# A change to a kernel

A Trainium2 kernel in raw Bass. Each change is traced through the code before it is run; then its result is given, and at the end why.

## The inputs

The reference program's inputs, by name, type and shape:

~~~text
L0_attn_x: float32 [2, 1024, 256]
L0_attn_Wq: float32 [256, 256]
L0_attn_Wk: float32 [64, 256]
L0_attn_Wv: float32 [64, 256]
L0_attn_Wo: float32 [256, 256]
L0_attn_bo: float32 [256]
L0_attn_q_norm_w: float32 [16]
L0_attn_k_norm_w: float32 [16]
L0_ffn_ln_gamma: float32 [256]
L0_ffn_ln_beta: float32 [256]
L0_ffn_spline_bases: float32 [64, 4, 16]
L0_ffn_spline_slopes: float32 [64, 4, 16]
L0_ffn_output_scale: float32 [64]
~~~

## The kernel

This version passes the check below. Parts that the changes do not touch are left out, as marked.

~~~python
from contextlib import ExitStack
import concourse.bass as bass
from concourse import mybir
import numpy as np
P = 128
B, T, C = 2, 1024, 256
NTOK = B * T
NT = NTOK // P
TB = T // P
H, G = 16, 4
D = C // H
R = H // G
HG = H + G
SLOTS = P // D
QKW = (H + G) * D
PROJ = QKW + G * D
VW = 32
SOFT_CAP = 50.0
MASKED = float(np.exp(np.float64(-SOFT_CAP)))
SCORE_SCALE = 1.0 / (np.sqrt(D) * SOFT_CAP)
RMS_EPS = 1e-6
LN_EPS = 1e-5
TILES, SLICE, GRID, CLUSTERS = 64, 4, 16, 8
PER = TILES // CLUSTERS
FG = 4
NF = NT // FG
BIG = 3.0e38
UMAX = float(np.float32(1.0 - 1e-6))
RSQRT_MAGIC = 1597463007.0
PRING = 4
ORING = 4
UNITS = [(s, kb) for s in range(NT) for kb in range(s % TB + 1)]
NU = len(UNITS)
LAST = [max(u for u, (s, _) in enumerate(UNITS) if s == t) for t in range(NT)]
PLAN = {
    -1: [("norm_a", 0, 1), ("tables",), ("norm_a", 1, 3), ("norm_b", 0, 1), ("turn", 0, 1), ("norm_b", 1, 3), ("project", 0),
         ("rope_a", 0, 1), ("turn", 1, 1), ("project", 1), ("rope_b", 0, 1), ("slopes",), ("signs",), ("rope_a", 1, 1),
         ("turn", 2, 2), ("project", 2), ("rope_b", 1, 1)],
    0: [("norm_a", 4, 4), ("project", 3), ("rope_a", 2, 2)],
    1: [("norm_b", 4, 4), ("rope_b", 2, 2), ("turn", 4, 2)],
    2: [("project", 4)],
    3: [("project", 5), ("rope_a", 4, 2), ("rope_b", 4, 2), ("turn", 6, 2)],
    4: [("project", 6)],
    5: [("project", 7), ("rope_a", 6, 2), ("rope_b", 6, 2)],
    7: [("suffix", 0)],
    8: [("norm_a", 8, 4)],
    9: [("norm_b", 8, 4), ("turn", 8, 2)], 10: [("project", 8)], 11: [("project", 9), ("rope_a", 8, 2)],
    12: [("rope_b", 8, 2)],
    13: [("turn", 10, 2)], 14: [("project", 10), ("ffn_a", 0)], 15: [("project", 11), ("rope_a", 10, 2)],
    16: [("rope_b", 10, 2)],
    17: [("ffn_b", 0), ("norm_a", 12, 4)],
    18: [("norm_b", 12, 4), ("turn", 12, 2)], 19: [("project", 12)], 20: [("project", 13), ("rope_a", 12, 2)],
    21: [("rope_b", 12, 2)],
    22: [("turn", 14, 2)], 23: [("project", 14), ("ffn_c", 0)], 24: [("project", 15), ("rope_a", 14, 2)],
    25: [("rope_b", 14, 2)],
    26: [("suffix", 1), ("ffn_d", 0)], 27: [("ffn_a", 1)], 28: [("ffn_e", 0)],
    29: [("ffn_b", 1)], 31: [("ffn_c", 1)], 33: [("ffn_d", 1)], 35: [("ffn_e", 1), ("ffn_a", 2)],
    36: [("ffn_b", 2)], 38: [("ffn_c", 2)], 40: [("ffn_d", 2)], 42: [("ffn_e", 2), ("ffn_a", 3)],
    43: [("ffn_b", 3)], 45: [("ffn_c", 3)], 47: [("ffn_d", 3)], 49: [("ffn_e", 3)],
    50: [("extremes",)], 51: [("extremes_row",)], 52: [("ffn_grid",)],
}
def plan(u, *task):
    PLAN.setdefault(u, []).append(task)
for _f, _u in enumerate((6, 10, 27, 30)):
    plan(_u, "base", _f)
_free = 8
for _s in range(NT):
    _free = max(_free, LAST[_s] + 3)
    if _free + 2 < NU:
        for _k, _name in enumerate(("out_norm", "out_turn", "out_project")):
            plan(_free + _k, _name, _s)
        _free += 2
    else:
        for _name in ("out_norm", "out_turn", "out_project"):
            plan(NU + 1, _name, _s)
for _f, _u in ((3, 53), (0, 56), (1, 59), (2, 62)):
    plan(_u, "pick_turn", _f)
    plan(_u + 1, "pick", _f)
PLAN = {u: PLAN[u] for u in sorted(PLAN)}
TASKS = [t for ts in PLAN.values() for t in ts]
FRONT = ("turn", "project", "suffix")
BACK = ("signs", "out_norm", "out_turn", "out_project", "extremes", "extremes_row", "pick_turn", "pick")
FRONT_USES = [t for t in TASKS if t[0] in FRONT]
BACK_USES = [t for t in TASKS if t[0] in BACK]
STATS = [t for t in TASKS if t[0] in ("norm_a", "ffn_a")]
ROPES = [t for t in TASKS if t[0] == "rope_a"]
MVRING = 4
PICKS = [t[1] for t in TASKS if t[0] == "pick"]
EARLY_F = tuple(f for f in range(NF) if TASKS.index(("pick", f)) < TASKS.index(("out_project", FG * f)))
assert all(f in EARLY_F or TASKS.index(("pick", f)) > TASKS.index(("out_project", FG * f + FG - 1)) for f in range(NF))
V_GAMMA, V_BETA, V_BO, V_KEY, V_GRID = 0, C, 2 * C, 3 * C, 3 * C + TILES
V_ALL = 3 * C + TILES + GRID
def build(nc, x, wproj, wo, vectors, tables, wnorm, grid_rows, ident, out):
    f32, bf16, i32 = mybir.dt.float32, mybir.dt.bfloat16, mybir.dt.int32
    ALU = mybir.AluOpType
    ACT = mybir.ActivationFunctionType
    X = mybir.AxisListType.X
    ctx = ExitStack()
    with ctx:
        def sb(name, shape, dt=f32):
            return ctx.enter_context(nc.sbuf_tensor(name, shape, dt))
        def pb(name, shape, dt=f32):
            return ctx.enter_context(nc.psum_tensor(name, shape, dt))
        def sem(name):
            return ctx.enter_context(nc.semaphore(name))
        xs = sb("xs", [P, NT, C])
        xn = sb("xn", [P, NT, C])
        xf = xn
        xnT = sb("xnT", [P, 2, 2, P])
# ... lines 110 to 112 left out
        tab = sb("tab", [P, TB, 2, 2, D])
        tab_raw = sb("tab_raw", [P, TB, 2, D])
        wn = sb("wn", [P, 2, 2, D])
        rows = sb("rows", [TILES, 2 * SLICE * GRID + 1])
        idn = sb("idn", [P, P])
        masked = sb("masked", [P, P])
        raw = sb("raw", [P, 2, QKW])
        rot = sb("rot", [P, 2, 2, QKW])
        sq = sb("sq", [P, 2, QKW])
        tmp = sb("tmp", [P, 2, QKW])
        parts = sb("parts", [P, 3, 2, QKW], bf16)
        combos = sb("combos", [P, 2, HG, SLOTS, D], bf16)
        qT = sb("qT", [P, TB, H, P], bf16)
        kT = sb("kT", [P, NT, G, P], bf16)
        val = sb("val", [P, NT, G, VW])
        suffix = sb("suffix", [P, B, TB - 1, G, D + 1])
        probs = sb("probs", [P, PRING, H, P])
        oT = sb("oT", [P, ORING, G * P])
        osum = sb("osum", [P, H, D + 1])
        oinv = sb("oinv", [P, H])
        y = sb("y", [P, C])
        yT = sb("yT", [P, 2, P])
        stats = sb("stats", [P, FG, 6])
        mv = sb("mv", [P, MVRING, FG, 2])
        rstd = sb("rstd", [P, MVRING, FG])
        ssq = sb("ssq", [P, 2, 2 * HG])
        rms = sb("rms", [P, 2, 2 * HG])
        newton = sb("newton", [P, 4, 2 * HG])
# ... lines 141 to 169 left out
        front = pb("front", [P, 512])
# ... lines 171 to 177 left out
        xn_ready = sem("xn_ready")
        front_filled, front_read = sem("front_filled"), sem("front_read")
        back_filled, back_read = sem("back_filled"), sem("back_read")
        combos_ready = sem("combos_ready")
        turned = sem("turned")
        scores_ready, tanh_done, exp_done, mask_done, pv_done = (
            sem(n) for n in ("scores_ready", "tanh_done", "exp_done", "mask_done", "pv_done"))
        oacc_read = sem("oacc_read")
        dve_chain = sem("dve_chain")
        pool_chain = sem("pool_chain")
        stats_ready = sem("stats_ready")
        rstd_ready = sem("rstd_ready")
        sq_ready = sem("sq_ready")
        cos_ready = sem("cos_ready")
        ssq_ready = sem("ssq_ready")
        rms_ready = sem("rms_ready")
        normed2 = sem("normed2")
        xf_ready = sem("xf_ready")
        base_ready = sem("base_ready")
        signs_ready = sem("signs_ready")
        signed = sem("signed")
        choice_ready = sem("choice_ready")
        slice_ready = sem("slice_ready")
        lowb_ready = sem("lowb_ready")
        signs_rhs = sem("signs_rhs")
        osum_ready = sem("osum_ready")
        y_ready = sem("y_ready")
        delta_ready = sem("delta_ready")
        delta_added = sem("delta_added")
        out_done = sem("out_done")
        front_use, back_use = FRONT_USES.index, BACK_USES.index
        block = ctx.enter_context(nc.Block())
        @block.sync
        def _(sp):
            sp.dma_start(xs[:, 0:1], x[:, 0:1]).then_inc(x_in[0], 16)
            sp.dma_start(wproj_sb[:], wproj).then_inc(wproj_in, 16)
            sp.dma_start(xs[:, 1:2], x[:, 1:2]).then_inc(x_in[1], 16)
            for i in range(2, len(xchunks)):
                t0, n = xchunks[i]
                sp.dma_start(xs[:, t0:t0 + n], x[:, t0:t0 + n]).then_inc(x_in[i], 16)
            for t in range(NT):
                sp.wait_ge(combos_ready, t + 1)
                if t:
                    sp.wait_ge(turned, 32 * t)
                if t >= TB:
                    sp.wait_ge(scores_ready, LAST[t - TB] + 1)
                sp.dma_start_transpose(qT[:, t % TB], combos[:, t % 2, 0:H].rearrange("p h s d -> p (h s d)"))\
                    .then_inc(turned, 16)
# ... lines 226 to 229 left out
            for f in range(NF):
                if f not in EARLY_F:
                    sp.wait_ge(delta_added, PICKS.index(f) + 1)
                    sp.dma_start(out[:, FG * f:FG * f + FG], xs[:, FG * f:FG * f + FG]).then_inc(out_done, 16)
                    n_out += 1
# ... lines 235 to 241 left out
        def _(pool):
            nc.gpsimd.memset(masked[:], MASKED).then_inc(const_ready, 1)
            nc.gpsimd.memset(ones[:], 1.0).then_inc(const_ready, 1)
            nc.gpsimd.memset(val[:, :, :, D:VW], 0.0).then_inc(pool_chain, 1)
            pool.wait_ge(pool_chain, 1)
            nc.gpsimd.memset(val[:, :, :, D:D + 1], 1.0).then_inc(const_ready, 1)
            chain = [1]
            def link(ins):
                chain[0] += 1
                ins.then_inc(pool_chain, 1)
                pool.wait_ge(pool_chain, chain[0])
            def every(v0):
                return vec[:, v0:v0 + C].rearrange("p (o c) -> p o c", o=1).broadcast_to([P, FG, C])
            POOL = nc.gpsimd
            def rsqrt(v, n):
                g0, a, b = (newton[:, k, 0:n] for k in range(3))
                link(POOL.tensor_scalar(g0.bitcast(i32), v.bitcast(i32), -0.5, RSQRT_MAGIC, ALU.mult, ALU.add))
                for _ in range(3):
                    link(POOL.tensor_tensor(a, v, g0, ALU.mult))
                    link(POOL.tensor_tensor(b, a, g0, ALU.mult))
                    link(POOL.tensor_scalar(b, b, -0.5, 1.5, ALU.mult, ALU.add))
                    link(POOL.tensor_tensor(g0, b, g0, ALU.mult))
                return g0
            def variance(task):
                k, n = STATS.index(task), FG if task[0] == "ffn_a" else task[2]
                pool.wait_ge(stats_ready, k + 1)
                v = newton[:, 3, 0:n]
                link(POOL.tensor_scalar(v, mv[:, k % MVRING, 0:n, 1], LN_EPS, None, ALU.add))
                r = rsqrt(v, n)
                POOL.tensor_copy(rstd[:, k % MVRING, 0:n], r).then_inc(rstd_ready, 1)
            def head_rms(t0, n):
                k, m = ROPES.index(("rope_a", t0, n)), n * HG
                qk = raw[:, t0 % 2:t0 % 2 + n]
                pool.wait_ge(front_read, front_use(("project", t0 + n - 1)) + 1)
                if k:
                    pool.wait_ge(ssq_ready, k)
                POOL.tensor_tensor(sq[:, 0:n], qk, qk, ALU.mult).then_inc(sq_ready, 1)
                if k >= 2:
                    t1, n1 = ROPES[k - 2][1:]
                    pool.wait_ge(combos_ready, t1 + n1)
                if k == 0:
                    pool.wait_ge(tab_ready, 1)
                heads = qk.rearrange("p n (h d) -> p n h d", d=D)
                rv = rot[:, k % 2, 0:n].rearrange("p n (h d) -> p n h d", d=D)
                for i in range(n):
                    for w, (h0, h1) in enumerate(((0, H), (H, HG))):
                        cos = tab[:, t0 % TB + i, 0, w:w + 1, :].broadcast_to([P, h1 - h0, D])
                        last = POOL.tensor_tensor(rv[:, i, h0:h1], heads[:, i, h0:h1], cos, ALU.mult)
                last.then_inc(cos_ready, 1)
                pool.wait_ge(ssq_ready, k + 1)
                mean, r = newton[:, 3, 0:m], rms[:, k % 2, 0:m]
                link(POOL.tensor_scalar(mean, ssq[:, k % 2, 0:m], 1.0 / D, None, ALU.mult))
                g0 = rsqrt(mean, m)
                link(POOL.tensor_tensor(r, mean, g0, ALU.mult))
                POOL.tensor_scalar(r, r, RMS_EPS, None, ALU.add).then_inc(rms_ready, 1)
            for u in range(-1, NU + 2):
                if 1 <= u <= NU and UNITS[u - 1][1] == UNITS[u - 1][0] % TB:
                    pool.wait_ge(exp_done, u)
                    pr = probs[:, (u - 1) % PRING]
                    POOL.affine_select(out=pr, in_=pr, pattern=[[0, H], [1, P]], compare_op=ALU.is_ge,
                                       fill=MASKED, base=0, channel_multiplier=-1).then_inc(mask_done, 1)
                for task in PLAN.get(u, ()):
# ... lines 304 to 310 left out
                    elif kind == "base":
                        if f == 0:
                            pool.wait_ge(vec_in, 16)
                        pool.wait_ge(xn_ready, FG * f + FG)
                        link(POOL.tensor_tensor(xs[:, fs], xs[:, fs], xn[:, fs], ALU.add))
                        POOL.tensor_tensor(xs[:, fs], xs[:, fs], every(V_BO), ALU.add).then_inc(base_ready, 1)
                    elif kind == "ffn_b":
                        pool.wait_ge(normed2, f + 1)
                        link(POOL.tensor_tensor(xf[:, fs], xf[:, fs], every(V_GAMMA), ALU.mult))
                        POOL.tensor_tensor(xf[:, fs], xf[:, fs], every(V_BETA), ALU.add).then_inc(xf_ready, 1)
                    elif kind == "ffn_c":
                        pool.wait_ge(signs_ready, f + 1)
                        slopes = ss[:].rearrange("p (o t) j -> p o (t j)", o=1).broadcast_to([P, FG, C])
                        POOL.tensor_tensor(big[:], big[:], slopes, ALU.mult).then_inc(signed, 1)
                    elif kind == "ffn_d":
                        pool.wait_ge(choice_ready, f + 1)
                        POOL.tensor_tensor(big[:].rearrange("p n (t j) -> p (n t) j", j=SLICE),
                                           xf[:, fs].rearrange("p n (t j) -> p (n t) j", j=SLICE),
                                           chosen[:, fs].rearrange("p n (t o) -> p (n t) o", o=1)
                                           .broadcast_to([P, FG * TILES, SLICE]), ALU.mult).then_inc(slice_ready, 1)
                    elif kind == "out_norm":
                        s = task[1]
                        pool.wait_ge(osum_ready, s + 1)
                        ob = oinv[:].rearrange("p (h o) -> p h o", o=1).broadcast_to([P, H, D])
                        POOL.tensor_tensor(y[:].rearrange("p (h d) -> p h d", d=D), osum[:, :, 0:D], ob, ALU.mult)\
                            .then_inc(y_ready, 1)
                    elif kind == "pick":
                        pool.wait_ge(delta_ready, PICKS.index(f) + 1)
                        for i in range(FG):
                            ob = chosen[:, FG * f + i].rearrange("p (t o) -> p t o", o=1).broadcast_to([P, TILES, SLICE])
                            db = delta[:, i:i + 1].broadcast_to([P, TILES, SLICE])
                            last = POOL.tensor_tensor(big[:, i].rearrange("p (t j) -> p t j", j=SLICE), ob, db, ALU.mult)
                        link(last)
                        if f not in EARLY_F:
                            pool.wait_ge(back_read, back_use(("out_project", FG * f + FG - 1)) + 1)
                        POOL.tensor_tensor(xs[:, fs], xs[:, fs], big[:], ALU.add).then_inc(delta_added, 1)
        @block.scalar
        def _(act):
            act.dma_start(idn[:], ident).then_inc(ident_in, 16)
            act.dma_start(wn[:], wnorm).then_inc(wn_in, 16)
            act.dma_start(tab_raw[:], tables).then_inc(tab_in, 16)
            act.dma_start(vec[:], vectors).then_inc(vec_in, 16)
            act.dma_start(rows[:], grid_rows).then_inc(rows_in, 16)
# ... lines 354 to 364 left out
        def _(pe):
            def take_front(task):
                n = front_use(task)
                if n:
                    pe.wait_ge(front_read, n)
            def take_back(task):
                n = back_use(task)
                if n:
                    pe.wait_ge(back_read, n)
            def score(u):
                s, kb = UNITS[u]
                kt = s - s % TB + kb
                if kb == 0:
                    pe.wait_ge(turned, 32 * (s + 1))
                if u:
                    pe.wait_ge(tanh_done, u)
                for g in range(G):
                    last = nc.tensor.matmul(scores[:, R * g:R * g + R, :], kT[:, kt, g, :],
                                            qT[:, s % TB, R * g:R * g + R, :], start=True, stop=True)
                last.then_inc(scores_ready, 1)
            def value(u):
# ... lines 386 to 392 left out
                if u == 0:
                    pe.wait_ge(const_ready, 3)
                pe.wait_ge(front_read, front_use(("project", kt)) + 1)
                for g in range(G):
                    for r in range(R):
# ... lines 398 to 402 left out
            def do(task):
# ... lines 404 to 445 left out
                elif kind == "out_turn":
                    take_back(task)
                    pe.wait_ge(y_ready, task[1] + 1)
                    for c in range(2):
                        last = nc.tensor.transpose(back[:, P * c:P * c + P], y[:, P * c:P * c + P], idn[:])
# ... lines 451 to 484 left out
        def _(dve):
            chain = [0]
            def link(ins):
                chain[0] += 1
                ins.then_inc(dve_chain, 1)
                dve.wait_ge(dve_chain, chain[0])
            V = nc.vector
            def moments(src, t0, n, k):
                if k >= MVRING:
                    dve.wait_ge(rstd_ready, k - MVRING + 1)
                if k:
                    dve.wait_ge(stats_ready, k)
                for i in range(n):
                    last = V.bn_stats(stats[:, i], src[:, t0 + i])
                link(last)
                for i in range(n):
                    last = V.bn_aggr(mv[:, k % MVRING, i], stats[:, i])
                last.then_inc(stats_ready, 1)
            def center(src, dst, t0, n, k):
                dve.wait_ge(rstd_ready, k + 1)
                for i in range(n):
                    yield V.tensor_scalar(dst[:, t0 + i], src[:, t0 + i], mv[:, k % MVRING, i, 0:1],
                                          rstd[:, k % MVRING, i:i + 1], ALU.subtract, ALU.mult)
            def rope_a(t0, n):
                k, m, half = ROPES.index(("rope_a", t0, n)), n * HG, D // 2
                heads = raw[:, t0 % 2:t0 % 2 + n].rearrange("p n (h d) -> p n h d", d=D)
                tv = tmp[:, 0:n].rearrange("p n (h d) -> p n h d", d=D)
                for i in range(n):
                    for w, (h0, h1) in enumerate(((0, H), (H, HG))):
                        for lo, hi in ((0, half), (half, D)):
                            sin = tab[:, t0 % TB + i, 1, w:w + 1, lo:hi].broadcast_to([P, h1 - h0, half])
                            last = V.tensor_tensor(tv[:, i, h0:h1, lo:hi], heads[:, i, h0:h1, D - hi:D - lo], sin, ALU.mult)
                last.then_inc(dve_chain, 1)
                chain[0] += 1
                dve.wait_ge(sq_ready, k + 1)
                V.tensor_reduce(ssq[:, k % 2, 0:m], sq[:, 0:n].rearrange("p n (h d) -> p (n h) d", d=D), X, ALU.add)\
                    .then_inc(ssq_ready, 1)
                dve.wait_ge(dve_chain, chain[0])
                dve.wait_ge(cos_ready, k + 1)
                link(V.tensor_tensor(rot[:, k % 2, 0:n], rot[:, k % 2, 0:n], tmp[:, 0:n], ALU.add))
            def rope_b(t0, n):
                k, m = ROPES.index(("rope_a", t0, n)), n * HG
                dve.wait_ge(rms_ready, k + 1)
                inv, rr = ssq[:, k % 2, 0:m], rot[:, k % 2, 0:n]
                link(V.reciprocal(inv, rms[:, k % 2, 0:m]))
                rall = rr.rearrange("p n (h d) -> p (n h) d", d=D)
                link(V.tensor_tensor(rall, rall, inv.rearrange("p (h o) -> p h o", o=1).broadcast_to([P, m, D]), ALU.mult))
                p1, p2, p3 = (parts[:, j, 0:n] for j in range(3))
                def lay(j, q_slots, k_slots):
                    for i in range(n):
                        c = combos[:, (t0 + i) % 2]
                        for h0, h1, places in ((0, H, q_slots), (H, HG, k_slots)):
                            count = len(range(SLOTS)[places])
                            v = parts[:, j, i, D * h0:D * h1].rearrange("p (h o d) -> p h o d", o=1, d=D)
                            yield i, V.tensor_copy(c[:, h0:h1, places], v.broadcast_to([P, h1 - h0, count, D]))
                link(V.tensor_copy(p1, rr))
                V.tensor_tensor(rr, rr, p1, ALU.subtract).then_inc(dve_chain, 1)
                chain[0] += 1
                if t0 + n > 2:
                    dve.wait_ge(turned, 32 * (t0 + n - 2))
                for _ in lay(0, slice(0, 3), slice(0, 7, 3)):
                    pass
                dve.wait_ge(dve_chain, chain[0])
                link(V.tensor_copy(p2, rr))
                V.tensor_tensor(p3, rr, p2, ALU.subtract).then_inc(dve_chain, 1)
                chain[0] += 1
                for _ in lay(1, slice(3, 6), slice(1, 8, 3)):
                    pass
                dve.wait_ge(dve_chain, chain[0])
                for j, (i, ins) in enumerate(lay(2, slice(6, 8), slice(2, 6, 3))):
                    if j % 2:
                        ins.then_inc(combos_ready, 1)
            def ffn_choose(f):
                fs = slice(FG * f, FG * f + FG)
                dve.wait_ge(signed, f + 1)
                link(V.tensor_reduce(tsc[:].rearrange("p n t -> p (n t)"), big[:].rearrange("p n (t j) -> p (n t) j", j=SLICE), X, ALU.add))
                link(V.tensor_reduce(csc[:], tsc[:].rearrange("p n (c k) -> p (n c) k", k=PER), X, ALU.add))
                kc = vec[:, V_KEY:V_KEY + TILES].rearrange("p (o t) -> p o t", o=1).broadcast_to([P, FG, TILES])
                link(V.scalar_tensor_tensor(key[:], tsc[:], float(PER), kc, ALU.mult, ALU.add))
                k3 = key[:].rearrange("p n (c k) -> p (n c) k", k=PER)
                cb = csc[:].rearrange("p (c o) -> p c o", o=1).broadcast_to([P, FG * CLUSTERS, PER])
                link(V.scalar_tensor_tensor(k3, cb, float(PER * P), k3, ALU.mult, ALU.add))
                link(V.tensor_reduce(best[:], key[:], X, ALU.max))
                bb = best[:].rearrange("p (n o) -> p n o", o=1).broadcast_to([P, FG, TILES])
                V.tensor_tensor(chosen[:, fs], key[:], bb, ALU.is_equal).then_inc(choice_ready, 1)
            def ffn_extremes(f):
                fs = slice(FG * f, FG * f + FG)
                oh = chosen[:, fs]
                dve.wait_ge(slice_ready, f + 1)
# ... lines 574 to 588 left out
                if f:
                    ins = V.tensor_tensor(low[:], low[:], key[:, 0:2], ALU.min)
                    if f == NF - 1:
                        ins.then_inc(lowb_ready, 1)
                    else:
                        link(ins)
            def do(task):
# ... lines 596 to 600 left out
                if kind == "norm_a":
                    t0, n = task[1:]
                    for i, (c0, cn) in enumerate(xchunks):
                        if c0 < t0 + n and t0 < c0 + cn:
                            dve.wait_ge(x_in[i], 16)
                    moments(xs, t0, n, STATS.index(task))
                elif kind == "norm_b":
                    t0, n = task[1:]
                    for ins in center(xs, xn, t0, n, STATS.index(("norm_a", t0, n))):
                        ins.then_inc(xn_ready, 1)
                elif kind == "turn":
                    n = task[2]
                    V.tensor_copy(xnT[:, task[1] % 2:task[1] % 2 + n].rearrange("p i c t -> p (i c t)"), front[:, 0:C * n]).then_inc(front_read, 1)
                elif kind == "project":
                    t = task[1]
                    if t == 0:
                        dve.wait_ge(const_ready, 3)
                    V.tensor_copy(val[:, t, :, 0:D], front[:, QKW:PROJ].rearrange("p (g d) -> p g d", g=G))
                    V.tensor_copy(raw[:, t % 2], front[:, 0:QKW]).then_inc(front_read, 1)
                    dve.wait_ge(front_read, front_use(task) + 1)
                elif kind == "tables":
                    dve.wait_ge(wn_in, 16)
                    dve.wait_ge(tab_in, 16)
                    for k in range(2):
                        for w in range(2):
                            last = V.tensor_tensor(tab[:, :, k, w], tab_raw[:, :, k], wn[:, k, w:w + 1].broadcast_to([P, TB, D]), ALU.mult)
                    last.then_inc(tab_ready, 1)
                elif kind == "slopes":
                    dve.wait_ge(rows_in, 16)
                    half = SLICE * GRID
                    link(V.tensor_reduce(sgn[:], rows[:, half:2 * half].rearrange("k (j g) -> k j g", g=GRID), X, ALU.add))
                    link(V.tensor_scalar(sgn[:], sgn[:], 1.0 / GRID, None, ALU.mult))
                    link(V.tensor_scalar(sgn_ge[:], sgn[:], 0.0, -1.0, ALU.is_ge, ALU.add))
                    link(V.scalar_tensor_tensor(sgn[:], sgn[:], 0.0, sgn_ge[:], ALU.is_gt, ALU.add))
                    dve.wait_ge(ident_in, 16)
                    V.tensor_tensor(sdiag[:], idn[0:TILES, 0:TILES].rearrange("k (t o) -> k t o", o=1).broadcast_to([TILES, TILES, SLICE]),
                                    sgn[:].rearrange("k (o j) -> k o j", o=1).broadcast_to([TILES, TILES, SLICE]), ALU.mult).then_inc(signs_rhs, 1)
                    link(V.tensor_scalar(rows[:, 0:2 * half], rows[:, 0:2 * half], rows[:, 2 * half:2 * half + 1], None, ALU.mult))
                elif kind == "rope_a":
                    rope_a(*task[1:])
                elif kind == "rope_b":
                    rope_b(*task[1:])
                elif kind == "signs":
                    V.tensor_copy(ss[:].rearrange("p t j -> p (t j)"), back[:, 0:C]).then_inc(back_read, 1)
                elif kind == "suffix":
                    V.tensor_copy(suffix[:, task[1]].rearrange("p q g d -> p (q g d)"),
                                  front[:, 0:(TB - 1) * G * (D + 1)]).then_inc(front_read, 1)
                elif kind == "out_norm":
                    s = task[1]
                    b, qt = divmod(s, TB)
                    acc = back[:].rearrange("p (g r w) -> p g r w", g=G, w=VW)
                    dst = osum[:].rearrange("p (g r) d -> p g r d", g=G)
                    if s:
                        dve.wait_ge(y_ready, s)
                    if qt < TB - 1:
                        if qt == 0:
                            dve.wait_ge(front_read, front_use(("suffix", b)) + 1)
                        sfx = suffix[:, b, qt].rearrange("p g (o d) -> p g o d", o=1).broadcast_to([P, G, R, D + 1])
                        ins = V.tensor_tensor(dst, acc[:, :, :, 0:D + 1], sfx, ALU.add)
                    else:
                        ins = V.tensor_copy(dst, acc[:, :, :, 0:D + 1])
                    ins.then_inc(back_read, 1)
                    dve.wait_ge(back_read, back_use(task) + 1)
                    V.reciprocal(oinv[:], osum[:, :, D]).then_inc(osum_ready, 1)
                elif kind == "out_turn":
                    V.tensor_copy(yT[:].rearrange("p c t -> p (c t)"), back[:, 0:C]).then_inc(back_read, 1)
                elif kind == "out_project":
                    s = task[1]
                    dve.wait_ge(base_ready, s // FG + 1)
                    if s // FG in EARLY_F:
                        dve.wait_ge(delta_added, PICKS.index(s // FG) + 1)
                    V.tensor_tensor(xs[:, s], xs[:, s], back[:, 0:C], ALU.add).then_inc(back_read, 1)
                elif kind == "ffn_a":
                    f = task[1]
                    moments(xn, FG * f, FG, STATS.index(task))
                elif kind == "ffn_b":
                    f = task[1]
                    dve.wait_ge(base_ready, f + 1)
                    tile = next(t for t in FRONT_USES if t[0] == "turn" and t[1] + t[2] == FG * f + FG)
                    dve.wait_ge(front_filled, front_use(tile) + 1)
                    for i, ins in enumerate(center(xn, xf, FG * f, FG, STATS.index(("ffn_a", f)))):
                        if i == FG - 1:
                            ins.then_inc(normed2, 1)
                elif kind == "ffn_c":
                    f = task[1]
                    fs = slice(FG * f, FG * f + FG)
                    dve.wait_ge(xf_ready, f + 1)
                    link(V.tensor_scalar(big[:], xf[:, fs], 0.0, -1.0, ALU.is_ge, ALU.add))
                    V.scalar_tensor_tensor(big[:], xf[:, fs], 0.0, big[:], ALU.is_gt, ALU.add).then_inc(signs_ready, 1)
                elif kind == "ffn_d":
                    ffn_choose(task[1])
                elif kind == "ffn_e":
                    ffn_extremes(task[1])
                elif kind == "extremes":
                    link(V.tensor_reduce(lowc[:], back[:, 0:P], X, ALU.min))
                    V.tensor_scalar(lowb[:], masked[:], 0.0, lowc[:], ALU.mult, ALU.add).then_inc(back_read, 1)
                elif kind == "extremes_row":
                    V.tensor_copy(lowr[:].rearrange("p a t -> p (a t)"), back[:, 0:P]).then_inc(back_read, 1)
# ... lines 699 to 726 left out
                elif kind == "pick":
# ... lines 728 to 730 left out
                    if PICKS.index(f):
                        dve.wait_ge(delta_added, PICKS.index(f))
                    for a in range(2):
                        last = V.tensor_tensor(bprod[:, :, a], back[:].rearrange("p (n a m) -> p n a m", n=FG, a=2)[:, :, a],
# ... lines 735 to 739 left out
                    link(V.tensor_tensor(delta[:], bsel[:, :, 1], u16[:, fs], ALU.mult))
                    V.tensor_tensor(delta[:], delta[:], bsel[:, :, 0], ALU.add).then_inc(delta_ready, 1)
            for u in range(-1, NU + 2):
                if u >= 2 and UNITS[u - 2][1] == UNITS[u - 2][0] % TB:
                    s = UNITS[u - 2][0]
                    dve.wait_ge(pv_done, u - 1)
                    if s >= ORING:
                        dve.wait_ge(back_filled, back_use(("out_norm", s - ORING)) + 1)
                    V.tensor_copy(oT[:, s % ORING], oacc[:, s % 2]).then_inc(oacc_read, 1)
                for task in PLAN.get(u, ()):
                    do(task)
def kernel(**inputs):
# ... lines 752 to 754 left out
    def tiled(w, n):
        return np.ascontiguousarray(w.reshape(n, P, -1).transpose(1, 0, 2))
# ... lines 757 to 764 left out
    tables = np.stack([np.concatenate([cos, cos], 1), np.concatenate([sin, -sin], 1)], 1)
# ... lines 766 to 781 left out
    args = [nc.dram_tensor(k, v.shape, mybir.dt.from_np(v.dtype), kind="ExternalInput").ap() for k, v in arrays.items()]
    out = nc.dram_tensor("out", (P, NT, C), mybir.dt.float32, kind="ExternalOutput").ap()
# ... lines 784 to 788 left out
~~~

## The check

Each version is built for the chip and then run in the instruction-level simulator with its race detector on. The run must end, and the outputs must be finite and agree with the reference within bounds. A version can fail by a data race, a semaphore race, a deadlock, NaN or inf, wrong values, a read of memory that it has not written, or a refusal by the build. The simulator fills memory that was never written with NaN and refuses most reads of bytes that still belong to an earlier tile.

## Change 1, to the kernel above

~~~diff
--- before.py
+++ after.py
@@ -33,39 +33,37 @@
 NU = len(UNITS)
 LAST = [max(u for u, (s, _) in enumerate(UNITS) if s == t) for t in range(NT)]
 PLAN = {
-    -1: [("norm_a", 0, 1), ("tables",), ("norm_a", 1, 3), ("norm_b", 0, 1), ("turn", 0, 1), ("norm_b", 1, 3), ("project", 0),
-         ("rope_a", 0, 1), ("turn", 1, 1), ("project", 1), ("rope_b", 0, 1), ("slopes",), ("signs",), ("rope_a", 1, 1),
-         ("turn", 2, 2), ("project", 2), ("rope_b", 1, 1)],
-    0: [("norm_a", 4, 4), ("project", 3), ("rope_a", 2, 2)],
-    1: [("norm_b", 4, 4), ("rope_b", 2, 2), ("turn", 4, 2)],
-    2: [("project", 4)],
-    3: [("project", 5), ("rope_a", 4, 2), ("rope_b", 4, 2), ("turn", 6, 2)],
-    4: [("project", 6)],
-    5: [("project", 7), ("rope_a", 6, 2), ("rope_b", 6, 2)],
-    7: [("suffix", 0)],
-    8: [("norm_a", 8, 4)],
-    9: [("norm_b", 8, 4), ("turn", 8, 2)], 10: [("project", 8)], 11: [("project", 9), ("rope_a", 8, 2)],
-    12: [("rope_b", 8, 2)],
-    13: [("turn", 10, 2)], 14: [("project", 10), ("ffn_a", 0)], 15: [("project", 11), ("rope_a", 10, 2)],
-    16: [("rope_b", 10, 2)],
-    17: [("ffn_b", 0), ("norm_a", 12, 4)],
-    18: [("norm_b", 12, 4), ("turn", 12, 2)], 19: [("project", 12)], 20: [("project", 13), ("rope_a", 12, 2)],
-    21: [("rope_b", 12, 2)],
-    22: [("turn", 14, 2)], 23: [("project", 14), ("ffn_c", 0)], 24: [("project", 15), ("rope_a", 14, 2)],
-    25: [("rope_b", 14, 2)],
-    26: [("suffix", 1), ("ffn_d", 0)], 27: [("ffn_a", 1)], 28: [("ffn_e", 0)],
-    29: [("ffn_b", 1)], 31: [("ffn_c", 1)], 33: [("ffn_d", 1)], 35: [("ffn_e", 1), ("ffn_a", 2)],
-    36: [("ffn_b", 2)], 38: [("ffn_c", 2)], 40: [("ffn_d", 2)], 42: [("ffn_e", 2), ("ffn_a", 3)],
-    43: [("ffn_b", 3)], 45: [("ffn_c", 3)], 47: [("ffn_d", 3)], 49: [("ffn_e", 3)],
-    50: [("extremes",)], 51: [("extremes_row",)], 52: [("ffn_grid",)],
+    -1: [("norm_a", 0, 2), ("tables",), ("norm_b", 0, 2), ("turn", 0, 2), ("project", 0), ("project", 1),
+         ("rope_a", 0, 2), ("norm_a", 2, 2), ("slopes",), ("rope_b", 0, 2), ("norm_b", 2, 2), ("turn", 2, 2), ("rope_c", 0, 2),
+         ("signs",)],
+    0: [("project", 2), ("norm_a", 4, 4)],
+    1: [("project", 3), ("rope_a", 2, 2), ("norm_b", 4, 4), ("rope_b", 2, 2)],
+    2: [("rope_c", 2, 2), ("turn", 4, 2)],
+    3: [("project", 4)],
+    4: [("project", 5), ("rope_a", 4, 2)],
+    6: [("rope_b", 4, 2)],
+    7: [("rope_c", 4, 2)],
+    8: [("turn", 6, 2)], 9: [("project", 6)], 10: [("project", 7), ("rope_a", 6, 2)],
+    11: [("suffix", 0), ("norm_a", 8, 4)], 12: [("rope_b", 6, 2)], 13: [("rope_c", 6, 2)],
+    14: [("norm_b", 8, 4), ("turn", 8, 2)], 15: [("project", 8)], 16: [("project", 9), ("rope_a", 8, 2)],
+    17: [("turn", 10, 2)], 18: [("project", 10)], 19: [("rope_b", 8, 2), ("project", 11)], 20: [("rope_c", 8, 2)],
+    21: [("rope_a", 10, 2), ("norm_a", 12, 4)], 23: [("norm_b", 12, 4)], 24: [("rope_b", 10, 2)], 25: [("rope_c", 10, 2)],
+    26: [("turn", 12, 2)], 27: [("project", 12)], 28: [("project", 13), ("rope_a", 12, 2)],
+    29: [("turn", 14, 2)], 30: [("project", 14)], 31: [("rope_b", 12, 2), ("project", 15)], 32: [("rope_c", 12, 2)],
+    33: [("suffix", 1), ("rope_a", 14, 2)], 34: [("ffn_a", 0)], 36: [("rope_b", 14, 2)], 37: [("rope_c", 14, 2)],
+    38: [("ffn_b", 0), ("ffn_a", 1)], 40: [("ffn_c", 0)], 41: [("ffn_d", 0), ("ffn_b", 1)], 42: [("ffn_e", 0), ("ffn_a", 2)],
+    44: [("ffn_c", 1)], 45: [("ffn_d", 1), ("ffn_b", 2)], 46: [("ffn_e", 1), ("ffn_a", 3)],
+    48: [("ffn_c", 2)], 49: [("ffn_d", 2), ("ffn_b", 3)], 50: [("ffn_e", 2)],
+    52: [("ffn_c", 3)], 53: [("ffn_d", 3)], 54: [("ffn_e", 3)],
+    55: [("extremes",)], 56: [("extremes_row",)], 57: [("ffn_grid",)],
 }
 def plan(u, *task):
     PLAN.setdefault(u, []).append(task)
-for _f, _u in enumerate((6, 10, 27, 30)):
+for _f, _u in enumerate((12, 20, 28, 35)):
     plan(_u, "base", _f)
-_free = 8
+_free = 12
 for _s in range(NT):
-    _free = max(_free, LAST[_s] + 3)
+    _free = max(_free, LAST[_s] + 3, 62 if _s == NT - FG else 0)
     if _free + 2 < NU:
         for _k, _name in enumerate(("out_norm", "out_turn", "out_project")):
             plan(_free + _k, _name, _s)
@@ -73,7 +71,7 @@
     else:
         for _name in ("out_norm", "out_turn", "out_project"):
             plan(NU + 1, _name, _s)
-for _f, _u in ((3, 53), (0, 56), (1, 59), (2, 62)):
+for _f, _u in ((3, 60), (0, 63), (1, 65), (2, 67)):
     plan(_u, "pick_turn", _f)
     plan(_u + 1, "pick", _f)
 PLAN = {u: PLAN[u] for u in sorted(PLAN)}
@@ -85,6 +83,7 @@
 STATS = [t for t in TASKS if t[0] in ("norm_a", "ffn_a")]
 ROPES = [t for t in TASKS if t[0] == "rope_a"]
 MVRING = 4
+RAW = 4
 PICKS = [t[1] for t in TASKS if t[0] == "pick"]
 EARLY_F = tuple(f for f in range(NF) if TASKS.index(("pick", f)) < TASKS.index(("out_project", FG * f)))
 assert all(f in EARLY_F or TASKS.index(("pick", f)) > TASKS.index(("out_project", FG * f + FG - 1)) for f in range(NF))
@@ -116,10 +115,10 @@
         rows = sb("rows", [TILES, 2 * SLICE * GRID + 1])
         idn = sb("idn", [P, P])
         masked = sb("masked", [P, P])
-        raw = sb("raw", [P, 2, QKW])
+        raw = sb("raw", [P, RAW, QKW])
         rot = sb("rot", [P, 2, 2, QKW])
         sq = sb("sq", [P, 2, QKW])
-        tmp = sb("tmp", [P, 2, QKW])
+        tmp = sb("tmp", [P, 2, 2, QKW])
         parts = sb("parts", [P, 3, 2, QKW], bf16)
         combos = sb("combos", [P, 2, HG, SLOTS, D], bf16)
         qT = sb("qT", [P, TB, H, P], bf16)
@@ -188,6 +187,7 @@
         stats_ready = sem("stats_ready")
         rstd_ready = sem("rstd_ready")
         sq_ready = sem("sq_ready")
+        sin_ready = sem("sin_ready")
         cos_ready = sem("cos_ready")
         ssq_ready = sem("ssq_ready")
         rms_ready = sem("rms_ready")
@@ -200,7 +200,6 @@
         slice_ready = sem("slice_ready")
         lowb_ready = sem("lowb_ready")
         signs_rhs = sem("signs_rhs")
-        osum_ready = sem("osum_ready")
         y_ready = sem("y_ready")
         delta_ready = sem("delta_ready")
         delta_added = sem("delta_added")
@@ -271,7 +270,7 @@
                 POOL.tensor_copy(rstd[:, k % MVRING, 0:n], r).then_inc(rstd_ready, 1)
             def head_rms(t0, n):
                 k, m = ROPES.index(("rope_a", t0, n)), n * HG
-                qk = raw[:, t0 % 2:t0 % 2 + n]
+                qk = raw[:, t0 % RAW:t0 % RAW + n]
                 pool.wait_ge(front_read, front_use(("project", t0 + n - 1)) + 1)
                 if k:
                     pool.wait_ge(ssq_ready, k)
@@ -328,12 +327,6 @@
                                            xf[:, fs].rearrange("p n (t j) -> p (n t) j", j=SLICE),
                                            chosen[:, fs].rearrange("p n (t o) -> p (n t) o", o=1)
                                            .broadcast_to([P, FG * TILES, SLICE]), ALU.mult).then_inc(slice_ready, 1)
-                    elif kind == "out_norm":
-                        s = task[1]
-                        pool.wait_ge(osum_ready, s + 1)
-                        ob = oinv[:].rearrange("p (h o) -> p h o", o=1).broadcast_to([P, H, D])
-                        POOL.tensor_tensor(y[:].rearrange("p (h d) -> p h d", d=D), osum[:, :, 0:D], ob, ALU.mult)\
-                            .then_inc(y_ready, 1)
                     elif kind == "pick":
                         pool.wait_ge(delta_ready, PICKS.index(f) + 1)
                         for i in range(FG):
@@ -507,53 +500,54 @@
                                           rstd[:, k % MVRING, i:i + 1], ALU.subtract, ALU.mult)
             def rope_a(t0, n):
                 k, m, half = ROPES.index(("rope_a", t0, n)), n * HG, D // 2
-                heads = raw[:, t0 % 2:t0 % 2 + n].rearrange("p n (h d) -> p n h d", d=D)
-                tv = tmp[:, 0:n].rearrange("p n (h d) -> p n h d", d=D)
+                heads = raw[:, t0 % RAW:t0 % RAW + n].rearrange("p n (h d) -> p n h d", d=D)
+                tv = tmp[:, k % 2, 0:n].rearrange("p n (h d) -> p n h d", d=D)
                 for i in range(n):
                     for w, (h0, h1) in enumerate(((0, H), (H, HG))):
                         for lo, hi in ((0, half), (half, D)):
                             sin = tab[:, t0 % TB + i, 1, w:w + 1, lo:hi].broadcast_to([P, h1 - h0, half])
                             last = V.tensor_tensor(tv[:, i, h0:h1, lo:hi], heads[:, i, h0:h1, D - hi:D - lo], sin, ALU.mult)
-                last.then_inc(dve_chain, 1)
-                chain[0] += 1
+                last.then_inc(sin_ready, 1)
                 dve.wait_ge(sq_ready, k + 1)
                 V.tensor_reduce(ssq[:, k % 2, 0:m], sq[:, 0:n].rearrange("p n (h d) -> p (n h) d", d=D), X, ALU.add)\
                     .then_inc(ssq_ready, 1)
-                dve.wait_ge(dve_chain, chain[0])
-                dve.wait_ge(cos_ready, k + 1)
-                link(V.tensor_tensor(rot[:, k % 2, 0:n], rot[:, k % 2, 0:n], tmp[:, 0:n], ALU.add))
+            def lay(t0, n, j, q_slots, k_slots, done=None):
+                for i in range(n):
+                    c = combos[:, (t0 + i) % 2]
+                    for h0, h1, places in ((0, H, q_slots), (H, HG, k_slots)):
+                        count = len(range(SLOTS)[places])
+                        v = parts[:, j, i, D * h0:D * h1].rearrange("p (h o d) -> p h o d", o=1, d=D)
+                        last = V.tensor_copy(c[:, h0:h1, places], v.broadcast_to([P, h1 - h0, count, D]))
+                    if done is not None:
+                        last.then_inc(done, 1)
             def rope_b(t0, n):
                 k, m = ROPES.index(("rope_a", t0, n)), n * HG
+                dve.wait_ge(sin_ready, k + 1)
+                dve.wait_ge(cos_ready, k + 1)
+                V.tensor_tensor(rot[:, k % 2, 0:n], rot[:, k % 2, 0:n], tmp[:, k % 2, 0:n], ALU.add).then_inc(dve_chain, 1)
+                chain[0] += 1
                 dve.wait_ge(rms_ready, k + 1)
                 inv, rr = ssq[:, k % 2, 0:m], rot[:, k % 2, 0:n]
                 link(V.reciprocal(inv, rms[:, k % 2, 0:m]))
                 rall = rr.rearrange("p n (h d) -> p (n h) d", d=D)
                 link(V.tensor_tensor(rall, rall, inv.rearrange("p (h o) -> p h o", o=1).broadcast_to([P, m, D]), ALU.mult))
-                p1, p2, p3 = (parts[:, j, 0:n] for j in range(3))
-                def lay(j, q_slots, k_slots):
-                    for i in range(n):
-                        c = combos[:, (t0 + i) % 2]
-                        for h0, h1, places in ((0, H, q_slots), (H, HG, k_slots)):
-                            count = len(range(SLOTS)[places])
-                            v = parts[:, j, i, D * h0:D * h1].rearrange("p (h o d) -> p h o d", o=1, d=D)
-                            yield i, V.tensor_copy(c[:, h0:h1, places], v.broadcast_to([P, h1 - h0, count, D]))
+                p1 = parts[:, 0, 0:n]
                 link(V.tensor_copy(p1, rr))
                 V.tensor_tensor(rr, rr, p1, ALU.subtract).then_inc(dve_chain, 1)
                 chain[0] += 1
                 if t0 + n > 2:
                     dve.wait_ge(turned, 32 * (t0 + n - 2))
-                for _ in lay(0, slice(0, 3), slice(0, 7, 3)):
-                    pass
+                lay(t0, n, 0, slice(0, 3), slice(0, 7, 3))
+            def rope_c(t0, n):
+                k = ROPES.index(("rope_a", t0, n))
+                rr, p2, p3 = rot[:, k % 2, 0:n], parts[:, 1, 0:n], parts[:, 2, 0:n]
                 dve.wait_ge(dve_chain, chain[0])
                 link(V.tensor_copy(p2, rr))
                 V.tensor_tensor(p3, rr, p2, ALU.subtract).then_inc(dve_chain, 1)
                 chain[0] += 1
-                for _ in lay(1, slice(3, 6), slice(1, 8, 3)):
-                    pass
+                lay(t0, n, 1, slice(3, 6), slice(1, 8, 3))
                 dve.wait_ge(dve_chain, chain[0])
-                for j, (i, ins) in enumerate(lay(2, slice(6, 8), slice(2, 6, 3))):
-                    if j % 2:
-                        ins.then_inc(combos_ready, 1)
+                lay(t0, n, 2, slice(6, 8), slice(2, 6, 3), combos_ready)
             def ffn_choose(f):
                 fs = slice(FG * f, FG * f + FG)
                 dve.wait_ge(signed, f + 1)
@@ -615,8 +609,10 @@
                     t = task[1]
                     if t == 0:
                         dve.wait_ge(const_ready, 3)
+                    if t >= RAW:
+                        dve.wait_ge(cos_ready, next(k for k, (_, t0, n) in enumerate(ROPES) if t0 + n > t - RAW) + 1)
                     V.tensor_copy(val[:, t, :, 0:D], front[:, QKW:PROJ].rearrange("p (g d) -> p g d", g=G))
-                    V.tensor_copy(raw[:, t % 2], front[:, 0:QKW]).then_inc(front_read, 1)
+                    V.tensor_copy(raw[:, t % RAW], front[:, 0:QKW]).then_inc(front_read, 1)
                     dve.wait_ge(front_read, front_use(task) + 1)
                 elif kind == "tables":
                     dve.wait_ge(wn_in, 16)
@@ -640,6 +636,8 @@
                     rope_a(*task[1:])
                 elif kind == "rope_b":
                     rope_b(*task[1:])
+                elif kind == "rope_c":
+                    rope_c(*task[1:])
                 elif kind == "signs":
                     V.tensor_copy(ss[:].rearrange("p t j -> p (t j)"), back[:, 0:C]).then_inc(back_read, 1)
                 elif kind == "suffix":
@@ -661,7 +659,9 @@
                         ins = V.tensor_copy(dst, acc[:, :, :, 0:D + 1])
                     ins.then_inc(back_read, 1)
                     dve.wait_ge(back_read, back_use(task) + 1)
-                    V.reciprocal(oinv[:], osum[:, :, D]).then_inc(osum_ready, 1)
+                    link(V.reciprocal(oinv[:], osum[:, :, D]))
+                    ob = oinv[:].rearrange("p (h o) -> p h o", o=1).broadcast_to([P, H, D])
+                    V.tensor_tensor(y[:].rearrange("p (h d) -> p h d", d=D), osum[:, :, 0:D], ob, ALU.mult).then_inc(y_ready, 1)
                 elif kind == "out_turn":
                     V.tensor_copy(yT[:].rearrange("p c t -> p (c t)"), back[:, 0:C]).then_inc(back_read, 1)
                 elif kind == "out_project":
~~~

### Trace

1. The hunks, in order.
- `PLAN`: new placement of most tasks, and a new kind `rope_c`. `norm_a`/`norm_b`/`turn` now start with pairs.
- `base` at 12, 20, 28, 35; `_free` starts at 12 and is held to 62 for tile 12; picks at 60 to 68.
- `RAW = 4`; `raw` goes from 2 to 4 slots, `tmp` gains a ring of 2 by `k % 2`.
- Semaphore `sin_ready` is added, `osum_ready` removed.
- Pool `head_rms` reads `raw[:, t0 % RAW...]`; Pool loses `out_norm`.
- DVE `rope_a` loses the add into `rot`; `rope_b` gains it; the second and third parts become `rope_c`; `lay` takes `done`.
- DVE `project` waits on `cos_ready`; DVE `out_norm` writes `y`.

2. Ropes. All are pairs now, so `ROPES` is (0,2), (2,2) ... (14,2), k = 0 to 7, and `STATS` is norm_a at 0, 2, 4, 8, 12, then ffn_a 0 to 3, indices 0 to 8.

3. Can `raw` be overwritten too early? Slot t % 4 is read by DVE sines, Pool squares and Pool cosines. Project 4 (u=3) computes `t0 + n > 0`, so k=0, and waits `cos_ready` 1. Project 8 (u=15): t-RAW=4, k=2, waits 3; Pool cosines 2 are at u=4. Project 14 (u=30): k=5, waits 6; Pool's are at u=21. The squares precede the cosines on Pool, and DVE also waited for `sq_ready` in `rope_a`. The sines are DVE reads, and `rope_b` waits `sin_ready`: rope_b 2 at u=1 before project 6 at 9, rope_b 8 at 19 before project 12 at 27, rope_b 10 at 24 before project 14 at 30. Slices 0:2 and 2:4 fit in 4 slots.

4. Are the bytes of `raw` and `tab` landed when the sines read them? `project` ends with `dve.wait_ge(front_read, front_use(task) + 1)`, a wait on an increment attached to the copy itself. `tables` lies before that wait in DVE order, so it has finished too. The Trainium skill states that DVE's drain alone does not make such a read safe; here a semaphore wait stands between.

5. `tmp` and `rot` in `rope_b`. The add is preceded by `dve.wait_ge(sin_ready, k + 1)` and `cos_ready`, k+1. It increments `dve_chain` without waiting, but the reciprocal's `link` then waits for the total, which needs both increments. The multiply on `rall` follows. The reciprocal writes `ssq[:, k % 2]`, which Pool read for the mean; `rms_ready` closes that. `tmp[:, k % 2]` is rewritten by rope_a k+2: rope_a 10 (k=5) at 21, rope_b 6 (k=3) at 12.

6. Does the split to `rope_c` break the chain? `rr - p1` increments and `rope_c` opens with `dve.wait_ge(dve_chain, chain[0])`. Tasks between, such as norm_b and turn in -1, only raise `chain[0]`, so the wait is at least as strong. `p2` is linked before `p3` and before `lay` 1; the second chain wait covers `p3` before `lay` 2. `parts` has one set for all k: the b/c pairs run at -1, 1/2, 6/7, 12/13, 19/20, 24/25, 31/32, 36/37, never crossed. `done` increments once per tile on the key copy, the last of that tile, as the old odd j did.

7. `combos` and `rot` reuse. `rope_b` waits `turned` 32·t0, so tile t0-1 must be transposed; its `rope_c` is already issued. On sync, tiles 8 and up wait scores `LAST[t - TB] + 1`; for rope_b 14 at u=36, tile 13 needs 21 scores, long past. Pool cosines k=5 (u=21) wait combos 8, given by rope_c 6 at 13; k=7 (u=33) waits 12, given by rope_c 10 at 25. No circle.

8. First trips on DVE and Pool. Pool in -1: variance 0, ropes 0, variance 1. DVE: norm_a 0, norm_b 0, turn, projects, rope_a 0, norm_a 2, slopes, rope_b 0, norm_b 2. Each DVE wait meets an earlier Pool step. At u=1 Pool waits exp 1, which needs score 0, which needs rope_c 0 in -1. Tile 2's first score is unit 3, fed by rope_c 2 at DVE u=2, which itself waits only `pv_done` 1, of unit 0. Later first units are 10, 21, 36, 39, 46, 57 against rope_c 7, 13, 20, 25, 32, 37.

9. `xnT` slots: turn 4 (u=2) follows projects 2 and 3 (0, 1); turn 6 (8) follows 4 and 5; turn 10 (17) follows 8 and 9; turn 14 (29) follows 12 and 13. A DVE project copy follows the PE's fill of `front`; the common wait is in left-out lines. A turn of two fills 512 fp32, the one bank of `front`. Value reads need project 4 by unit 14 (at 3), 8 by 36 (at 15), 15 by the end (31). Suffix 0 at 11 follows project 7, suffix 1 at 33 follows 15.

10. `moments` ring: index 8 (u=46) reuses slot 0, last read by norm_b 12 (u=23). Indices 5, 6, 7 reuse slots read by u=14 or before. `ffn_b` finds turns ending at 4, 8, 12, 16, all present, and base 0 to 3 precede u=38. `big` runs c, d, e per f: 40-42, 44-46, 48-50, 52-54, never overlapping; ffn_b 1 at 41 touches other tiles of `xf`. The scratch inside `ffn_extremes` is partly left out.

11. Output schedule: out_norm at 12, 14, 16, 18, 20, 23, 30, 38, 40, 42, 44, 48, 62, 64, 66, then 73. `oT` copy of tile 4 at u=16 waits out_norm 0 (12); tile 11 at 47 waits out_norm 7 (38); tile 15 at 73 waits 11. Pick 3 at 61 precedes out_project 12 at 64, so `EARLY_F` is (3,); pick 0 at 64 follows out_project 3, and the assertion holds.

12. New DVE `out_norm`. `osum` is closed by the `back_read` wait on its own increment, `oinv` by `link`. `y_ready` now comes from the product on DVE and PE still waits s+1. May `y` be overwritten while PE transposes it? Out_turn s on DVE copies `back`, which is behind PE's fill, and out_norm s+1 is later: u=64 lists out_project 12 before out_norm 13. Removing Pool's block removes only the `osum_ready` wait, which no printed line still uses.

13. One changed interleaving: pick_turn 0 falls between out_turn 12 and out_project 12, so `yT` must survive it. The destination of pick_turn's copy is in left-out lines; nothing printed shows it writing `yT`. `back` itself passes through `take_back`.

14. Space: `raw` and `tmp` grow by 2560 bytes each, 5120 per partition. The printed buffers with the obvious weights come to about 187 KB of about 208 KiB usable; the left-out small buffers prevent a total. Semaphore count is unchanged. The moved product is an ordinary DVE operation on SBUF.

15. No fault follows from the printed lines. The riskiest new access is the four-slot `raw` overwrite, closed by `dve.wait_ge(cos_ready, next(...) + 1)` together with the `sin_ready` wait in `rope_b`. Residual doubt lies in left-out PE lines and the space total. The forecast is that the version passes.

Verdict before the run: it passes the check (chance of passing: 82 in 100).

### Result

The version passed the check.

## Why change 1 passed

A near version failed with a data race:

~~~text
RaceCondition: Single-core race (core 0)
WRITE(raw) without proper synchronization with prior op READ(raw) which is Pool instruction #162, but this WRITE is only synchronized with Pool instructions through #161.
Prior Instruction I-475 :  PL TensorTensor wait:S[combos_ready]>=6 out=[dt.float32@rot_set:[[1280, 128], [1, 256]]] in=[dt.float32@raw_set:[[640, 128], [1, 256]], dt.float32@tab_set:[[512, 128], [0, 16], [1, 16]]] op=AluOpType.mult 
Current Instruction I-3722 : DVE TensorCopy out=[dt.float32@raw_set:[[640, 128], [1, 320]]] in=[dt.float32@front_set:[[512, 128], [1, 320]]]  update:S[front_read]++1
~~~

From that version to this one:

~~~diff
--- before.py
+++ after.py
@@ -84,4 +84,5 @@
 ROPES = [t for t in TASKS if t[0] == "rope_a"]
 MVRING = 4
+RAW = 4
 PICKS = [t[1] for t in TASKS if t[0] == "pick"]
 EARLY_F = tuple(f for f in range(NF) if TASKS.index(("pick", f)) < TASKS.index(("out_project", FG * f)))
@@ -115,5 +116,5 @@
         idn = sb("idn", [P, P])
         masked = sb("masked", [P, P])
-        raw = sb("raw", [P, 2, QKW])
+        raw = sb("raw", [P, RAW, QKW])
         rot = sb("rot", [P, 2, 2, QKW])
         sq = sb("sq", [P, 2, QKW])
@@ -270,5 +271,5 @@
             def head_rms(t0, n):
                 k, m = ROPES.index(("rope_a", t0, n)), n * HG
-                qk = raw[:, t0 % 2:t0 % 2 + n]
+                qk = raw[:, t0 % RAW:t0 % RAW + n]
                 pool.wait_ge(front_read, front_use(("project", t0 + n - 1)) + 1)
                 if k:
@@ -500,5 +501,5 @@
             def rope_a(t0, n):
                 k, m, half = ROPES.index(("rope_a", t0, n)), n * HG, D // 2
-                heads = raw[:, t0 % 2:t0 % 2 + n].rearrange("p n (h d) -> p n h d", d=D)
+                heads = raw[:, t0 % RAW:t0 % RAW + n].rearrange("p n (h d) -> p n h d", d=D)
                 tv = tmp[:, k % 2, 0:n].rearrange("p n (h d) -> p n h d", d=D)
                 for i in range(n):
@@ -609,6 +610,8 @@
                     if t == 0:
                         dve.wait_ge(const_ready, 3)
+                    if t >= RAW:
+                        dve.wait_ge(cos_ready, next(k for k, (_, t0, n) in enumerate(ROPES) if t0 + n > t - RAW) + 1)
                     V.tensor_copy(val[:, t, :, 0:D], front[:, QKW:PROJ].rearrange("p (g d) -> p g d", g=G))
-                    V.tensor_copy(raw[:, t % 2], front[:, 0:QKW]).then_inc(front_read, 1)
+                    V.tensor_copy(raw[:, t % RAW], front[:, 0:QKW]).then_inc(front_read, 1)
                     dve.wait_ge(front_read, front_use(task) + 1)
                 elif kind == "tables":
~~~

The riskiest place is `raw`, because moving the `rot` add from `rope_a` to `rope_b` also moves DVE's `cos_ready` wait. In the earlier passing kernel that wait ended `rope_a`, so two slots sufficed.

The near version has two slots. Its message names a Pool multiply that waits `combos_ready` >= 6. By `ROPES[k - 2]` this is k = 4, tiles 8 and 9: the first cosine multiply, reading slot 0. DVE's write is likely project 10 (u=18), also slot 0, placed before `rope_b` 8 (u=19). DVE had waited only for `sq_ready`, so it was ordered through the squares (#161), not through #162. Project 14 (u=30), before `rope_b` 12 (u=31), has the same shape (not run as a separate fault).

With `RAW = 4`, project 10 writes slot 2, last used by tile 6 (k = 3). The new line in `project` asks for `cos_ready` 4, and `rope_b` 6 at u=12 has already waited for it. Every project from tile 4 on follows such a `rope_b`, so in this plan the four slots are what decide, and the new wait states the rule in code.

The rule, from the message and code: an overwrite must be ordered after the other engine's last read. `sq_ready` precedes that read.

On a chip. No chip run of this version is shown, and a pass in the simulator leaves that open.

The trace in hindsight. Step 3 decided it; its slots and counts recount correctly, and step 15 names the right access.
Step 6 is false in that norm_b and turn "only raise `chain[0]`": they increment `xn_ready` and `front_read` and leave `chain[0]` alone, so the wait that opens `rope_c` 0 asks for exactly the count that `rope_b` 0 left, and its conclusion stands.
Step 8 is false in "waits only `pv_done` 1": that wait heads the u=2 loop trip, and `rope_c` itself waits on `dve_chain`.
Step 13 is false in "One changed interleaving": pick_turn 0, 1 and 2 (u=63, 65, 67) each fall between an out_turn and its out_project (tiles 12, 13, 14).
Steps 9, 10 and 13 leaned on left-out lines, and step 14 on guessed weight sizes. The pass settles, for the simulator, the space, `yT` and PE-side doubts.

To carry over. When a wait on another engine's read is moved into a later task, check every overwrite now placed between the old and new wait. Count the ring slots against the plan, and ask whether the remaining semaphore fires before or after the last read.
